# A change to a kernel

A Trainium2 kernel in raw Bass. Each change is traced through the code before it is run; then its result is given, and at the end why.

## The kernel

This version passes the check below. Parts that the changes do not touch are left out, as marked.

~~~python
import concourse.bass as bass
from concourse import mybir
from concourse.alu_op_type import AluOpType as ALU
from contextlib import ExitStack
def flamingo(nc, x, ctx_kv, g_xattn, g_ffn, Wq, bq, Wk, bk, Wv, bv, Wo, bo, w_router, w1, w2, w3, out):
    f32, f32r, i32, bf16 = mybir.dt.float32, mybir.dt.float32r, mybir.dt.int32, mybir.dt.bfloat16
    ACT, AX = mybir.ActivationFunctionType, mybir.AxisListType
    B, SQ, EMB = x.shape
    SK = ctx_kv.shape[2]
    HEADS, HD = 16, EMB // 16
    KC = 3
    KW = SK // KC
    P = 128
    DC = EMB // P
    PAIRS = HEADS // 2
    SKP = SK + 1
    QW = 2 * SQ
    KQ = SKP + QW
    LN_EPS = 1e-5
    ONE_ROW = 96
    NSLOT = 3
    NX = 16
    GB = 4
    NG = B // GB
    NE, _, F = w1.shape
    TOK = B * SQ
    TOP = 2
# ... lines 28 to 31 left out
    EARLY, SNAP = 28, 4
    TW = 64
# ... lines 34 to 40 left out
    with ctx, late:
        def sb(name, shape, dt=f32):
            return ctx.enter_context(nc.sbuf_tensor(name, shape, dt))
        def sem(name):
            return ctx.enter_context(nc.semaphore(name))
# ... lines 46 to 63 left out
        negmax = sb("negmax", [SQ, 2, 2, 4])
# ... lines 65 to 82 left out
        before, ones = sb("before", [SQ, SQ], bf16), sb("ones", [SQ, SQ], bf16)
# ... lines 84 to 86 left out
        taken, taken_c = sb("taken", [1, NE + 1]), sb("taken_c", [1, NE])
        n_cmp = sb("n_cmp", [1, NE, PER_E])
        n_tiles, n_rest, ct_a, ct_b, n_gap = (sb(n, [1, NE]) for n in ("n_tiles", "n_rest", "ct_a", "ct_b", "n_gap"))
        e_cmp, e_mul, e_mul2 = (sb(n, [1, TW, NE]) for n in ("e_cmp", "e_mul", "e_mul2"))
        e_tile, s_tile, w_tile, w_pad = (sb(n, [1, TW]) for n in ("e_tile", "s_tile", "w_tile", "w_pad"))
        e_idx, s_idx, w_idx = (sb(n, [1, TW], i32) for n in ("e_idx", "s_idx", "w_idx"))
# ... lines 93 to 95 left out
        stack = late.enter_context(nc.sbuf_tensor("stack", [ONE_ROW + 1, NSLOT, PAIRS, KQ], f32r))
# ... lines 97 to 101 left out
        ps = ctx.enter_context(nc.psum_tensor("ps", [P, 8, 512], f32))
        WARM = 56
        MAXB, EXPB, PVB, BA, BB_, BC = 0, 2, 4, 5, 6, 7
# ... lines 105 to 108 left out
        s_ctx = [sem(f"s_ctx{n}") for n in range(NSLOT)]
        s_stack = [sem(f"s_stack{n}") for n in range(NSLOT)]
        s_nmrow = [[sem(f"s_nmrow{h}{n}") for n in range(NSLOT)] for h in range(2)]
# ... lines 112 to 120 left out
        s_v_ps, s_v = sem("s_v_ps"), sem("s_v")
        s_max_ps, s_max, s_nm_ps, s_nm_t = (sem(n) for n in ("s_max_ps", "s_max", "s_nm_ps", "s_nm_t"))
# ... lines 123 to 131 left out
        s_slot, s_slots = sem("s_slot"), sem("s_slots")
# ... lines 133 to 135 left out
        s_tot, s_map = sem("s_tot"), sem("s_map")
# ... lines 137 to 141 left out
        s_a, s_b, s_silu, s_h, s_h_ps, s_h_t, s_y_ps, s_y = (sem(f"f_{n}") for n in ("a", "b", "silu", "h", "h_ps", "h_t", "y_ps", "y"))
        FIRST, LAST = -3, B
        SPARE = 32 * DC + 16 * (B - GB * (SNAP + 1))
# ... lines 145 to 150 stand in the diff
            return 16 * TOP * sum(len(UNITS[u]) for u in range(g, n, 2))
        def wait(eng, s, v):
            if v > 0:
# ... lines 154 to 159 stand in the diff
            return xa[:, n % NX, :]
        def bc_e(ap):
            return ap.rearrange("p (b o) -> p b o", o=1).broadcast_to([SQ, GB, NE])
        def bc_b(ap):
            return ap.rearrange("p (o e) -> p o e", o=1).broadcast_to([SQ, GB, NE])
        block = ctx.enter_context(nc.Block())
        @block.sync
        def _(sp):
            def load_ctx(b):
                wait(sp, s_v_ps, KC * (b - NSLOT + 1))
                sp.dma_start(ctx_t[:, b % NSLOT, :, :], ctx_kv[b, :, :].rearrange("(c p) s -> p c s", p=P)).then_inc(s_ctx[b % NSLOT], 16)
            def load_x(g):
                if g >= 4:
                    wait(sp, s_xn2, GB * (g - 3))
                    for n in range(GB):
                        wait(sp, s_x2st[n], 16 * (g - 3))
# ... lines 176 to 185 left out
            def store_x2(b):
                wait(sp, s_st2, b + 1)
# ... lines 188 to 202 left out
            for i in range(FIRST, LAST + 1):
                s, a = live(i + 2), live(i + 3)
                if s is not None:
                    if s < 2:
                        sp.wait_ge(s_split0, 1)
                    wait(sp, s_exp_ps, 12 * (s - NSLOT + 1))
                    wait(sp, s_klo, DC * (s + 1))
                    sp.sem_inc(s_met_sp, 1)
                    wait(sp, s_qlo, s + 1)
                    src, dst = split[:, s % 2, :, :].bitcast(f32), stack[:, place_of(s), :, :].bitcast(f32)
                    for g in range(2 if s == 0 else 4):
                        rows, pr = slice(32 * g, 32 * g + 32), slice(DC * g, DC * g + DC)
                        sp.dma_start(dst[0:32, pr, 0:SKP], src[rows, :, KHI:KHI + SKP]).then_inc(s_stack[s % NSLOT], 16)
                        sp.dma_start(dst[0:32, pr, SKP:KQ], src[rows, :, QHI:QHI + QW]).then_inc(s_stack[s % NSLOT], 16)
                        sp.dma_start(dst[32:64, pr, :], src[rows, :, KLO:KLO + KQ]).then_inc(s_stack[s % NSLOT], 16)
                        sp.dma_start(dst[64:96, pr, :], src[rows, :, KHI:KHI + KQ]).then_inc(s_stack[s % NSLOT], 16)
# ... lines 219 to 243 left out
                if i == LAST - 4:
                    sp.wait_ge(s_map, 1)
                    for g in range(2):
                        sp.wait_ge(s_scat[g], placed(SNAP + 1, g))
                    sp.sem_inc(s_met_sp, 1)
                    for t in range(NI):
                        load_idx(t)
                if i == LAST - 2:
# ... lines 252 to 262 stand in the diff
            store_x2(B - 1)
            store_xn2(B - 1)
            for t in range(TILES):
                sp.wait_ge(s_add[t % NI], 16 * (t // NI + 1))
                sp.sem_inc(s_done, 1)
                if t + NI == EARLY:
                    sp.wait_ge(s_map, 2)
                    for g in range(2):
                        sp.wait_ge(s_scat[g], placed(NU, g))
# ... lines 272 to 275 left out
        def _(gp):
# ... lines 277 to 291 left out
            for n in range(NSLOT):
                gp.memset(stack[ONE_ROW:ONE_ROW + 1, n, :, 0:SKP].bitcast(f32), 1.0).then_inc(s_one, 1)
            gp.wait_ge(s_one, NSLOT)
# ... lines 295 to 298 left out
            def nm_rows(c, half):
                wait(gp, s_nm_t, 2 * c + half + 1)
                wait(gp, s_exp_ps, 12 * (c - NSLOT + 1))
                gp.sem_inc(s_met_gp, 1)
                dst = stack[ONE_ROW:ONE_ROW + 1, place_of(c), 4 * half:4 * half + 4, :].bitcast(f32)
                for h in range(2):
                    gp.dma_start(dst[:, :, SKP + SQ * h:SKP + SQ * h + SQ],
                                 negmax_t[4 * h:4 * h + 4, half, :].bitcast(f32)).then_inc(s_nmrow[half][c % NSLOT], 16)
            def place(u, j, k):
                gp.wait_ge(s_slots, u + 1)
                gp.sem_inc(s_met_gp, 1)
                gp.indirect_dma_start(table, bass.IndirectOffsetOnAxis(ap=slots_i[:, u % 2, GB * k + j:GB * k + j + 1], axis=0),
                                      pay[:, UNITS[u][j], k, :], None).then_inc(s_scat[u % 2], 16)
            def step(i):
# ... lines 313 to 317 left out
                if r is not None:
                    gp.wait_ge(s_rstd2, r + 1)
                    wait(gp, s_xn2_ps, r - GB + 1)
                    gp.sem_inc(s_met_gp, 1)
                    wait(gp, s_xn2st[r % GB], 16 * (r // GB))
                    gp.tensor_scalar(xn2[:, r % GB, :], xrow(r), mv2[:, r % 2, 0:1], rstd2[:, r % 2:r % 2 + 1], ALU.subtract, ALU.mult).then_inc(s_xn2, 1)
# ... lines 324 to 341 left out
                if a is not None:
                    gp.wait_ge(s_q_raw, a + 1)
                    wait(gp, s_qlo, a)
                    if a >= 2:
                        gp.sem_inc(s_met_gp, 1)
                        gp.wait_ge(s_stack[(a - 2) % NSLOT], 256 * ((a - 2) // NSLOT + 1))
# ... lines 348 to 358 left out
                if i == 0:
# ... lines 360 to 362 left out
                    gp.iota(pay[:, :, :, :], pattern=[[SQ, B], [0, TOP], [0, 2]], base=0, channel_multiplier=1).then_inc(s_pay0, 1)
# ... lines 364 to 376 left out
            def gather(t):
                gp.wait_ge(s_idx_in[t % NI], 16 * (t // NI + 1))
                wait(gp, s_xg_ps, t - NXG + 1)
# ... lines 380 to 382 left out
            def add(t):
# ... lines 384 to 388 left out
                gp.indirect_dma_start(out, bass.IndirectOffsetOnAxis(ap=idx[:, t % NI, 0:1], axis=0), y[:, t % NY, :], None,
                                      compute_op=ALU.add).then_inc(s_add[t % NI], 16)
            AHEAD = 4
            for i in range(FIRST, LAST):
                step(i)
            step(LAST)
            for t in range(0, TILES + 1):
                if t + AHEAD == EARLY:
                    gp.wait_ge(s_spare, SPARE)
# ... lines 398 to 405 stand in the diff
        def _(act):
            def load_x(g):
# ... lines 408 to 414 left out
            act.dma_start(gates_in[:, 0:1], g_xattn.rearrange("(a b) -> a b", a=1).broadcast_to([SQ, 1])).then_inc(s_gate, 16)
            act.dma_start(gates_in[:, 1:2], g_ffn.rearrange("(a b) -> a b", a=1).broadcast_to([SQ, 1])).then_inc(s_gate, 16)
# ... lines 417 to 424 left out
            def turned(t):
                act.wait_ge(s_xg_ps, t + 1)
                wait(act, s_b, t - NS + 1)
# ... lines 428 to 433 left out
            def route_exp(u):
                act.wait_ge(s_shift, u + 1)
                act.activation(r_exp[:, :], r_exp[:, :], ACT.Exp).then_inc(s_rexp, 1)
            def value_out(s, ch, bank):
                act.wait_ge(s_v_ps, KC * s + ch + 1)
                if ch == 0:
                    wait(act, s_pv, 4 * (s - NSLOT + 1))
                act.activation(v_sb[:, s % NSLOT, ch, :, 0:HD], ps[0:KW, bank, 0:EMB].rearrange("p (h d) -> p h d", d=HD), ACT.Copy).then_inc(s_v, 1)
# ... lines 442 to 445 left out
            def step(i):
                e, b, c, s, a = (live(i + n) for n in (-1, 0, 1, 2, 3))
                r = i - 2 if 0 <= i - 2 < B - 1 else None
                for k in range(12):
                    if b is not None:
                        g, ch = k // 3, k % 3
                        act.wait_ge(s_exp_ps, 12 * b + k + 1)
                        if ch == 0:
                            wait(act, s_pv, 4 * b + g - 1)
# ... lines 455 to 467 left out
                    if k == 2 and e is not None:
                        act.wait_ge(s_pv, 4 * e + 4)
                        wait(act, s_ot_ps, e)
                        act.activation(pv_t[:, :, :], ps[:, PVB, 0:4 * SQ], ACT.Copy).then_inc(s_pv_t, 1)
                    if k == 3 and a is not None:
                        act.wait_ge(s_xn_ps, a + 1)
                        wait(act, s_q_ps, a)
                        act.activation(xn_t[:, :, :], ps[:, BB_, P:P + DC * SQ], ACT.Copy).then_inc(s_xn_t, 1)
                    if k in ((7, 9) if i == FIRST else (4, 9)) and a is not None:
                        m = k // 9
                        act.wait_ge(s_k_ps, DC * a + m + 1)
                        if a >= 2:
                            act.wait_ge(s_stack[(a - 2) % NSLOT], 256 * ((a - 2) // NSLOT + 1))
                        act.activation(split[:, a % 2, m, KHI:KHI + SK], ps[:, BB_ if m else BC, 0:SK], ACT.Identity, bias=bk_sb[:, m:m + 1]).then_inc(s_khi, 1)
                    if k == 6 and c is not None:
                        negmax_out(c, 0, BA)
                    if k == 6 and a is not None:
                        act.wait_ge(s_q_ps, a + 1)
                        wait(act, s_qhi, a)
# ... lines 487 to 489 left out
                        if i == FIRST:
                            load_out_weights(1)
                            act.dma_start(bo_sb[:, :], bo.rearrange("(a b) -> a b", a=1).broadcast_to([SQ, EMB])).then_inc(s_bo, 16)
                            act.dma_start(wr_sb[:, :], w_router).then_inc(s_wr, 16)
                    if k == 7 and s is not None:
                        value_out(s, 1, BC)
                    if k == 8 and e is not None:
                        act.wait_ge(s_on_ps, e + 1)
                        wait(act, s_o_ps, e)
                        act.activation(o_t[:, :, :], ps[:, BA, 0:DC * SQ], ACT.Copy).then_inc(s_o_t, 1)
                    if k == 10 and r is not None:
# ... lines 501 to 508 stand in the diff
                act.wait_ge(s_nm_ps, 2 * c + half + 1)
                if c > 0:
                    act.wait_ge(s_nmrow[half][(c - 1) % NSLOT], 32 * ((c - 1) // NSLOT + 1))
                act.activation(negmax_t[:, half, :], ps[0:8, bank, 0:SQ], ACT.Copy).then_inc(s_nm_t, 1)
            def stack_first(groups):
# ... lines 514 to 516 left out
                src, dst = split[:, 0, :, :].bitcast(f32), stack[:, place_of(0), :, :].bitcast(f32)
                for g in groups:
                    rows, pr = slice(32 * g, 32 * g + 32), slice(DC * g, DC * g + DC)
                    act.dma_start(dst[0:32, pr, 0:SKP], src[rows, :, KHI:KHI + SKP]).then_inc(s_stack[0], 16)
                    act.dma_start(dst[0:32, pr, SKP:KQ], src[rows, :, QHI:QHI + QW]).then_inc(s_stack[0], 16)
# ... lines 522 to 537 left out
                act.activation(o_t[:, :, :], ps[:, BA, 0:DC * SQ], ACT.Copy).then_inc(s_o_t, 1)
            def norm_turned(r):
                act.wait_ge(s_xn2_ps, r + 1)
# ... lines 541 to 546 stand in the diff
                    wait(act, s_h, t)
                    act.activation(silu[:, :], ps[:, AB, 0:F], ACT.Silu).then_inc(s_silu, 1)
                if t == 0:
                    attention_out(B - 1)
                if t > 0:
                    act.wait_ge(s_h_ps, t)
                    wait(act, s_y_ps, t - 1)
# ... lines 554 to 569 left out
        def _(dve):
            chain = [0]
            def link(ins):
                chain[0] += 1
                ins.then_inc(s_link, 1)
                dve.wait_ge(s_link, chain[0])
            def halve1(g):
                dve.tensor_scalar(half1[:, :], mv1[:, g % 2, :, 1], LN_EPS, -0.5, ALU.add, ALU.mult).then_inc(s_half1, 1)
            def polish1(g):
# ... lines 579 to 581 left out
                dve.scalar_tensor_tensor(out=rstd1[:, g % 2, :], in0=lnt1[:, :], scalar=1.5, in1=lnr1[:, :], op0=ALU.add,
                                         op1=ALU.mult).then_inc(s_rstd1, 1)
                dve.wait_ge(s_rstd1, g + 1)
            def polish2(r):
# ... lines 586 to 588 left out
                dve.scalar_tensor_tensor(out=rstd2[:, r % 2:r % 2 + 1], in0=lnt2[:, :], scalar=1.5, in1=lnr2[:, :], op0=ALU.add,
                                         op1=ALU.mult).then_inc(s_rstd2, 1)
            def route(u, part):
# ... lines 592 to 608 left out
                if part == 1:
# ... lines 610 to 614 left out
                    wait(dve, s_rank, u)
                    dve.tensor_tensor(bothu, r_mask[:, 0, 0:n, :], r_mask[:, 1, 0:n, :], ALU.add).then_inc(s_both, 1)
                if part == 2:
                    wait(dve, s_rexp, u)
# ... lines 619 to 624 left out
                    else:
                        dve.wait_ge(s_cum, u)
                        dve.tensor_tensor(cum[:, u % 2, :], cum[:, (u - 1) % 2, :], r_new[:, :], ALU.add).then_inc(s_cum, 1)
                if part == 3:
                    dve.wait_ge(s_rank, u + 1)
                    bank = BB_ if u < NU - 1 else BA
                    dve.tensor_tensor(r_slot[:, 0:n, :], ps[0:SQ, bank, RK:RK + nn].rearrange("p (b e) -> p b e", e=NE), over_b(e_cap[:, :]),
                                      ALU.add).then_inc(s_slot, 1)
# ... lines 633 to 641 left out
                if part == 5:
                    dve.wait_ge(s_slot, u + 1)
# ... lines 644 to 648 left out
                    wait(dve, s_scat[u % 2], 16 * placed_before(u))
                    dve.tensor_copy(slots_i[:, u % 2, :].rearrange("p (k b) -> p k b", k=TOP)[:, :, 0:n], picked).then_inc(s_slots, 1)
            dve.wait_ge(s_heads, 3)
            link(dve.tensor_reduce(q_mask[:, :], head_rows[:, :].rearrange("p (g h) -> p h g", h=2), axis=AX.X, op=ALU.add))
            dve.tensor_scalar(q_mask[:, :], q_mask[:, :], float(HD) ** -0.5, None, ALU.mult).then_inc(s_msk, 1)
# ... lines 654 to 659 left out
            link(last)
            halve1(0)
            polish1(0)
# ... lines 663 to 670 stand in the diff
                        dve.tensor_scalar(xn[:, :], xrow(a), mv1[:, a // GB % 2, a % GB, 0:1], rstd1[:, a // GB % 2, a % GB:a % GB + 1],
                                          ALU.subtract, ALU.mult).then_inc(s_xn, 1)
                    if k == 4 and e is not None:
# ... lines 674 to 677 left out
                        wait(dve, s_on_ps, e)
                        dve.tensor_tensor(o_nat[:, :].rearrange("p (h d) -> p h d", d=HD), heads[:, :, 0:HD],
                                          rsum[:, :].rearrange("p (h o) -> p h o", o=1).broadcast_to([SQ, HEADS, HD]), ALU.mult).then_inc(s_o_nat, 1)
                    if k == 10 and e is not None:
                        dve.wait_ge(s_o_ps, e + 1)
                        dve.wait_ge(s_xb, e + 1)
                        dve.scalar_tensor_tensor(out=xrow(e), in0=ps[0:SQ, BA, 0:EMB], scalar=tanh_g[:, 0:1], in1=xrow(e),
                                                 op0=ALU.mult, op1=ALU.add).then_inc(s_x2, 1)
                    if k in (5, 10) and a is not None:
                        m = k // 10
                        dve.wait_ge(s_khi, DC * a + m + 1)
                        dve.scalar_tensor_tensor(out=split[:, a % 2, m, KLO:KLO + SK], in0=ps[:, BB_ if m else BC, 0:SK], scalar=bk_sb[:, m:m + 1],
                                                 in1=split[:, a % 2, m, KHI:KHI + SK].bitcast(f32), op0=ALU.add,
                                                 op1=ALU.subtract).then_inc(s_klo, 1)
                    if k % 3 != 2 and c is not None:
                        t = k // 3 * 2 + k % 3
                        half, p4 = t // 4, t % 4
# ... lines 695 to 701 stand in the diff
                    if k == 1 and r is not None:
                        polish2(r)
                    if k == 1 and i % GB == 0 and 1 <= i // GB + 1 < NG:
# ... lines 705 to 717 left out
                                halve1(g)
                    if k == 11 and e is not None:
                        dve.wait_ge(s_st2, e + 1)
# ... lines 721 to 731 stand in the diff
                    if routed is not None and k in (2, 5, 8):
                        if k == 2:
                            dve.wait_ge(s_lg, GB * routed + GB)
                        route(routed, (2, 5, 8).index(k))
                    if routed is not None and k == 11:
                        route(routed, 3)
                    if settled is not None and k in (2, 5):
                        route(settled, 4 if k == 2 else 5)
                if i == -2:
                    dve.wait_ge(s_tanh, 1)
                    dve.wait_ge(s_bo, 16)
                    link(dve.tensor_scalar(bo_gated[:, :], bo_sb[:, :], tanh_g[:, 0:1], None, ALU.mult))
# ... lines 744 to 748 left out
                    dve.scalar_tensor_tensor(out=bo_gated[:, :], in0=ps[0:SQ, BA, 0:EMB], scalar=tanh_g[:, 0:1], in1=bo_gated[:, :],
                                             op0=ALU.mult, op1=ALU.add).then_inc(s_bog, 1)
                if i == 2:
# ... lines 752 to 755 left out
                    dve.tensor_scalar(floors[:, :], iota_c[0:1, 0:PER_E], float(P), P - 0.5, ALU.mult, ALU.add)
                    link(dve.tensor_scalar(thresh[:, :], iota_c[0:1, 0:PER_E], float(P), None, ALU.mult))
            tile_no = iota_c[0:1, 0:TW]
            def counted(bank, col, limits):
                counts = ps[0:1, bank, col:col + NE].rearrange("p (e o) -> p e o", o=1).broadcast_to([1, NE, PER_E])
                link(dve.tensor_tensor(n_cmp[:, :, :], counts, limits[:, :].rearrange("p (o n) -> p o n", o=1).broadcast_to([1, NE, PER_E]), ALU.is_gt))
            def summed(src):
                link(dve.tensor_copy(ct_a[:, :], src[:, :]))
                old, new, d = ct_a, ct_b, 1
                while d < NE:
                    dve.tensor_copy(new[:, 0:d], old[:, 0:d])
# ... lines 767 to 800 stand in the diff
                    dve.wait_ge(s_tot, 2)
                    counted(BC, 0, thresh)
                    link(dve.tensor_reduce(n_tiles[:, :], n_cmp[:, :, :], axis=AX.X, op=ALU.add))
                    link(dve.tensor_scalar(n_tiles[:, :], n_tiles[:, :], 1.0, None, ALU.max))
                    dve.tensor_tensor(n_gap[:, :], taken[:, 1:NE + 1], n_tiles[:, :], ALU.subtract)
                    link(dve.tensor_tensor(n_rest[:, :], n_tiles[:, :], taken[:, 0:NE], ALU.subtract))
                    link(dve.tensor_scalar(n_gap[:, :], n_gap[:, :], float(PER_E), None, ALU.add))
# ... lines 808 to 819 stand in the diff
            def heads_out(e):
                dve.wait_ge(s_ot_ps, e + 1)
                heads = ps[0:SQ, BA, :].rearrange("p (h c) -> p h c", c=32)
# ... lines 823 to 825 left out
                dve.tensor_tensor(o_nat[:, :].rearrange("p (h d) -> p h d", d=HD), heads[:, :, 0:HD],
                                  rsum[:, :].rearrange("p (h o) -> p h o", o=1).broadcast_to([SQ, HEADS, HD]), ALU.mult).then_inc(s_o_nat, 1)
            def residual(e):
                dve.wait_ge(s_o_ps, e + 1)
                dve.wait_ge(s_xb, e + 1)
                dve.scalar_tensor_tensor(out=xrow(e), in0=ps[0:SQ, BA, 0:EMB], scalar=tanh_g[:, 0:1], in1=xrow(e),
                                         op0=ALU.mult, op1=ALU.add).then_inc(s_x2, 1)
# ... lines 833 to 837 left out
                dve.tensor_scalar(half2[:, :], mv2[:, e % 2, 1:2], LN_EPS, -0.5, ALU.add, ALU.mult).then_inc(s_half2, 1)
            def last_norm(r):
# ... lines 840 to 843 left out
                dve.tensor_scalar(xn2[:, r % GB, :], xrow(r), mv2[:, r % 2, 0:1], rstd2[:, r % 2:r % 2 + 1], ALU.subtract, ALU.mult).then_inc(s_xn2_end, 1)
            def take_logits(r):
                dve.wait_ge(s_lg_ps, r + 1)
                dve.tensor_copy(lg[:, r // GB % 2, r % GB, :], ps[0:SQ, BB_, LG:LG + NE]).then_inc(s_lg, 1)
            for i in range(FIRST, LAST):
                step(i)
            polish2(B - 2)
            for t in range(TILES + 1):
                if t == 2:
                    residual(B - 1)
                if t < TILES:
                    dve.wait_ge(s_silu, t + 1)
                    dve.wait_ge(s_b, t + 1)
# ... lines 857 to 863 stand in the diff
                    take_logits(B - 1)
                    dve.wait_ge(s_lg, B)
                    route(NU - 1, 0)
                if t > 0:
# ... lines 868 to 871 left out
                    dve.tensor_scalar(y[:, (t - 1) % NY, :], ps[:, YB, 0:EMB], idx[:, (t - 1) % NI, 1:2].bitcast(f32), None, ALU.mult).then_inc(s_y, 1)
# ... lines 873 to 884 left out
        def _(pe):
# ... lines 886 to 888 left out
            def exps(b, k):
# ... lines 890 to 892 left out
                if k % 6 == 0:
                    pe.wait_ge(s_nmrow[k // 6][b % NSLOT], 32 * (b // NSLOT + 1))
                wait(pe, s_exp, 12 * b + k - 1)
# ... lines 896 to 900 left out
            def values(b, g):
                pe.wait_ge(s_exp, 12 * b + 3 * g + 3)
                if g == 0:
                    if b == 0:
                        pe.wait_ge(s_vpad, 1)
                    pe.wait_ge(s_v, KC * (b + 1))
                    wait(pe, s_pv_t, b)
                for ch in range(KC):
                    for j in range(4):
                        head = 8 * (j // 2) + 2 * g + j % 2
                        last = pe.matmul(ps[32 * j:32 * j + 32, PVB, SQ * g:SQ * g + SQ], v_sb[:, b % NSLOT, ch, head, :],
                                         probs[:, g % 2, ch, SQ * j:SQ * j + SQ], start=(ch == 0), stop=(ch == KC - 1))
                last.then_inc(s_pv, 1)
# ... lines 914 to 922 stand in the diff
                for n in range(DC):
                    last = pe.matmul(ps[0:KW, bank, 0:EMB], ctx_t[:, s % NSLOT, n, KW * ch:KW * ch + KW], wv_sb[:, n, :], start=(n == 0), stop=(n == DC - 1))
                last.then_inc(s_v_ps, 1)
            def key_proj(a, m, bank):
                for n in range(DC):
                    last = pe.matmul(ps[:, bank, 0:SK], wk_sb[:, n, P * m:P * m + P], ctx_t[:, a % NSLOT, n, :], start=(n == 0), stop=(n == DC - 1))
                last.then_inc(s_k_ps, 1)
            def negmax_turn(c, half, bank):
                pe.wait_ge(s_max, 8 * c + 4 * half + 4)
                pe.transpose(ps[0:8, bank, 0:SQ], negmax[:, half, :, :].rearrange("p a b -> p (a b)"), ident[0:SQ, 0:SQ]).then_inc(s_nm_ps, 1)
# ... lines 933 to 955 left out
                        last = pe.matmul(ps[0:SQ, bank, RK + NE * j:RK + NE * j + NE], ones[:, :], cum[:, (u - 1) % 2, :], start=False, stop=(j == n - 1))
                last.then_inc(s_rank, 1)
# ... lines 958 to 964 stand in the diff
                    if k == 1 and e is not None:
                        values(e, 3)
# ... lines 967 to 970 left out
                    if k == 0 and s is not None:
# ... lines 972 to 975 left out
                        elif i <= 1:
                            pe.wait_ge(s_nm_t, 2 * i + 1)
                        else:
                            pe.wait_ge(s_x2, i - 1)
                        value_proj(s, 0, BA)
# ... lines 981 to 988 stand in the diff
                            negmax_turn(b, 1, BB_)
                        if a is not None:
                            pe.wait_ge(s_xn, a + 1)
                            for m in range(DC):
                                last = pe.transpose(ps[:, BB_, P + SQ * m:P + SQ * m + SQ], xn[:, P * m:P * m + P], ident[0:SQ, 0:SQ])
                            last.then_inc(s_xn_ps, 1)
                    if k == (6 if i == FIRST else 2) and a is not None:
                        if c is not None:
                            pe.wait_ge(s_v, KC * c + 3)
# ... lines 998 to 1001 left out
                        pe.wait_ge(s_ctx[a % NSLOT], 16 * (a // NSLOT + 1))
                        key_proj(a, 0, BC)
                    if k == 3 and e is not None:
                        if s is not None:
                            pe.wait_ge(s_v, KC * s + 1)
# ... lines 1007 to 1021 left out
                    if k == 5 and c is not None:
                        if e is not None:
                            pe.wait_ge(s_o_nat, e + 1)
                        else:
                            pe.wait_ge(s_v, KC * s + 1)
                        negmax_turn(c, 0, BA)
                    if k == 6 and s is not None:
                        if a is not None:
                            pe.wait_ge(s_klo, DC * a + 1)
                        else:
                            pe.wait_ge(s_v, KC * c + 3)
                        value_proj(s, 1, BC)
                    if k == 7 and e is not None:
                        if c is not None:
                            pe.wait_ge(s_nm_t, 2 * c + 1)
# ... lines 1037 to 1040 left out
                    if k == 8 and a is not None:
                        pe.wait_ge(s_q_raw, a + 1)
                        key_proj(a, 1, BB_)
                    if k == 9 and r is not None:
                        if s is not None:
                            pe.wait_ge(s_v, KC * s + 2)
                        elif c is not None:
                            pe.wait_ge(s_v, KC * c + 3)
# ... lines 1049 to 1054 stand in the diff
                            pe.wait_ge(s_wo, 64)
                        pe.wait_ge(s_o_t, e + 1)
                        for n in range(DC):
                            last = pe.matmul(ps[0:SQ, BA, 0:EMB], o_t[:, n, :], wo_sb[:, n, :], start=(n == 0), stop=(n == DC - 1))
                        last.then_inc(s_o_ps, 1)
                    if k == 10 and i == B - 1:
                        pe.wait_ge(s_max, 8 * B)
                        turn_rows(0)
                    if k == 11 and s is not None:
                        if r is not None:
                            pe.wait_ge(s_xn2_t, r + 1)
                        else:
                            pe.wait_ge(s_v, KC * s + 2)
                        value_proj(s, 2, BC)
                    if k == 11 and r is not None:
                        if a is not None:
                            pe.wait_ge(s_klo, DC * a + 2)
                        elif b is not None:
                            pe.wait_ge(s_nm_t, 2 * b + 2)
                        else:
                            pe.wait_ge(s_lg, i - 2)
# ... lines 1076 to 1082 stand in the diff
                    for m in range(DC):
                        last = pe.transpose(ps[:, 0, NE * m:NE * m + NE], wr_sb[:, P * m:P * m + P], ident[0:NE, 0:NE])
                    last.then_inc(s_wr_ps, 1)
                    pe.wait_ge(s_bvb, 1)
                    pe.wait_ge(s_wo, 64)
                    pe.wait_ge(s_v, 1)
# ... lines 1089 to 1091 left out
            def turn_rows(t):
                pe.wait_ge(s_xg[t % NXG], 16 * (t // NXG + 1))
                wait(pe, s_xg_t, t)
# ... lines 1095 to 1117 left out
            def total():
                pe.wait_ge(s_cum, NU)
                pe.matmul(ps[0:1, BC, 0:NE], ones[:, 0:1], cum[:, (NU - 1) % 2, :], start=True, stop=True).then_inc(s_tot, 1)
            pe.wait_ge(s_map, 1)
# ... lines 1122 to 1128 left out
            for t in range(TILES + 1):
                o, m, x1 = t - 1, t, t + 1
                e_o = e_m
                if m < TILES:
# ... lines 1133 to 1136 left out
                    wait(pe, s_silu, m)
                    inner(m, (w1_sb[:, 0], w1_sb[:, 1]), AB, e_m, s_a)
                if o >= 0:
                    pe.wait_ge(s_h, o + 1)
                    wait(pe, s_h_t, o)
# ... lines 1142 to 1159 left out
                if m < TILES:
                    wait(pe, s_h, m)
                    inner(m, (w3_lo, w3_hi), BB, e_m, s_b)
                if t == 0:
                    pe.wait_ge(s_xn2_t, B - 2)
                    pe.wait_ge(s_xn2, B - 1)
                    turn2(B - 2, BC)
# ... lines 1167 to 1172 stand in the diff
                    pe.wait_ge(s_lg, B - 1)
                    logits(B - 1, BB_, LG)
                if o >= 0:
# ... lines 1176 to 1179 left out
                    wait(pe, s_y, o)
# ... lines 1181 to 1205 left out
~~~

## The check

Each version is built for the chip and then run in the instruction-level simulator with its race detector on. The run must end, and the outputs must be finite and agree with the reference within bounds. A version can fail by a data race, a semaphore race, a deadlock, NaN or inf, wrong values, a read of memory that it has not written, or a refusal by the build. The simulator fills memory that was never written with NaN and refuses most reads of bytes that still belong to an earlier tile.

## Change 1, to the kernel above

~~~diff
--- before.py
+++ after.py
@@ -145,6 +145,12 @@
         LG, RK, CT = 384, 400, 440
         UNITS = [list(range(n, n + GB)) for n in range(0, B, GB)]
         NU = len(UNITS)
+        def routed_in(i):
+            if i == B - 1:
+                return NU - 2
+            return (i - 6) // GB if i >= 6 and (i - 6) % GB == 0 and (i - 6) // GB < NU - 2 else None
+        def settled_in(i):
+            return (i - 7) // GB if i >= 7 and (i - 7) % GB == 0 and (i - 7) // GB < NU - 2 else None
         def placed_before(u):
             return TOP * sum(len(UNITS[n]) for n in range(u % 2, u, 2))
         def placed(n, g):
@@ -154,6 +160,8 @@
                 eng.wait_ge(s, v)
         def place_of(n):
             return (n - B) % NSLOT
+        def max_banks(c, t):
+            return (BB_, BC) if c == B - 1 and t in (3, 5) else (MAXB, MAXB + 1)
         def live(n):
             return n if 0 <= n < B else None
         def xrow(n):
@@ -252,11 +260,11 @@
                     sp.wait_ge(s_exp_ps, 12 * (B - 2))
                     sp.sem_inc(s_met_sp, 1)
                     sp.wait_ge(s_stack[(B - 1) % NSLOT], 256 * ((B - 1) // NSLOT + 1))
-                    sp.wait_ge(s_nmrow[1][(B - 2) % NSLOT], 32 * ((B - 2) // NSLOT + 1))
+                if i == LAST - 1:
+                    sp.wait_ge(s_nmrow[0][(B - 1) % NSLOT], 32 * ((B - 1) // NSLOT + 1))
                     sp.dma_start(w3_hi[:, :, :], w3[:, P:2 * P, :].rearrange("e p f -> p e f")).then_inc(s_w13, 16)
                     load_w2(0)
-                if i == LAST - 1:
-                    sp.wait_ge(s_nmrow[0][(B - 1) % NSLOT], 32 * ((B - 1) // NSLOT + 1))
+                    sp.wait_ge(s_nmrow[1][(B - 1) % NSLOT], 32 * ((B - 1) // NSLOT + 1))
                     for c in range(1, FC):
                         load_w2(c)
             store_xn2(B - 2)
@@ -398,8 +406,8 @@
                     stored(B)
                 if t + AHEAD < TILES:
                     gather(t + AHEAD)
-                if t < 2 * GB * TOP:
-                    place(NU - 2 + t // (GB * TOP), t % (GB * TOP) // TOP, t % TOP)
+                if 0 <= t - 1 < 2 * GB * TOP:
+                    place(NU - 2 + (t - 1) // (GB * TOP), (t - 1) % (GB * TOP) // TOP, (t - 1) % TOP)
                 if t > 0:
                     add(t - 1)
         @block.scalar
@@ -501,8 +509,8 @@
                         act.wait_ge(s_xn2_ps, r + 1)
                         wait(act, s_lg_ps, r - GB + 1)
                         act.activation(xn2_t[:, r % GB, :, :], ps[:, BC, 0:DC * SQ], ACT.Copy).then_inc(s_xn2_t, 1)
-                    if k == 10 and i >= 6 and (i - 6) % GB == 0 and (i - 6) // GB < NU - 1:
-                        route_exp((i - 6) // GB)
+                    if k == 10 and routed_in(i) is not None and i < B - 1:
+                        route_exp(routed_in(i))
                     if k == 10 and i == B - 1:
                         turned(0)
             def negmax_out(c, half, bank):
@@ -541,6 +549,7 @@
                 act.wait_ge(s_lg_ps, r - GB + 1)
                 act.activation(xn2_t[:, r % GB, :, :], ps[:, BC, 0:DC * SQ], ACT.Copy).then_inc(s_xn2_t, 1)
             root2(B - 2)
+            route_exp(NU - 2)
             for t in range(TILES + 1):
                 if t < TILES:
                     act.wait_ge(s_a, t + 1)
@@ -663,8 +672,8 @@
             def step(i):
                 e, c, a = live(i - 1), live(i + 1), live(i + 3)
                 r = i - 2 if 0 <= i - 2 < B - 1 else None
-                routed = (i - 6) // GB if i >= 6 and (i - 6) % GB == 0 and (i - 6) // GB < NU - 1 else None
-                settled = (i - 7) // GB if i >= 7 and (i - 7) % GB == 0 and (i - 7) // GB < NU - 1 else None
+                routed = routed_in(i)
+                settled = settled_in(i)
                 for k in range(12):
                     if k == 0 and a is not None:
                         wait(dve, s_xn_ps, a)
@@ -695,7 +704,8 @@
                         dve.wait_ge(s_max_ps, 8 * c + t + 1)
                         if p4 == 0:
                             wait(dve, s_nm_ps, 2 * c + half - 1)
-                        dve.tensor_reduce(negmax[:, half, :, p4], ps[0:SQ, MAXB:MAXB + 2, 0:SK], axis=AX.X, op=ALU.max, negate=True).then_inc(s_max, 1)
+                        m1, m2 = max_banks(c, t)
+                        dve.tensor_reduce(negmax[:, half, :, p4], ps[0:SQ, m1:m2 + 1, 0:SK], axis=AX.X, op=ALU.max, negate=True).then_inc(s_max, 1)
                     if k == 10 and e is not None:
                         dve.wait_ge(s_x2, e + 1)
                         dve.bn_stats(st2[:, :], xrow(e)).then_inc(s_st2, 1)
@@ -721,11 +731,11 @@
                         wait(dve, s_xn2, e - 1)
                         link(dve.bn_aggr(mv2[:, e % 2, :], st2[:, :]))
                         dve.tensor_scalar(half2[:, :], mv2[:, e % 2, 1:2], LN_EPS, -0.5, ALU.add, ALU.mult).then_inc(s_half2, 1)
-                    if k == 11 and i == GB * SNAP + 8:
+                    if k == 11 and i == GB * SNAP + 7:
                         dve.wait_ge(s_tot, 1)
                         counted(BB_, CT, floors)
-                    if i == GB * SNAP + 9 and k in (2, 5, 8):
-                        early_map((2, 5, 8).index(k))
+                    if i in (GB * SNAP + 8, GB * SNAP + 9) and k in (2, 5, 8):
+                        early_map(3 * (i - GB * SNAP - 8) + (2, 5, 8).index(k))
                     if k == 11 and r is not None:
                         dve.wait_ge(s_lg_ps, r + 1)
                         dve.tensor_copy(lg[:, r // GB % 2, r % GB, :], ps[0:SQ, BB_, LG:LG + NE]).then_inc(s_lg, 1)
@@ -767,34 +777,40 @@
                     link(dve.tensor_tensor(new[:, d:NE], old[:, d:NE], old[:, 0:NE - d], ALU.add))
                     old, new, d = new, old, 2 * d
                 return old
-            def over_t(ap):
-                return ap.rearrange("p (o e) -> p o e", o=1).broadcast_to([1, TW, NE])
-            def owners(ends):
-                link(dve.tensor_tensor(e_cmp[:, :, :], over_t(ends), tile_no.rearrange("p (t o) -> p t o", o=1).broadcast_to([1, TW, NE]), ALU.is_le))
-                dve.tensor_reduce(e_tile[:, :], e_cmp[:, :, :], axis=AX.X, op=ALU.add)
-            def weighed(gaps, sizes):
-                dve.tensor_tensor(e_mul[:, :, :], e_cmp[:, :, :], over_t(gaps), ALU.mult)
-                link(dve.tensor_tensor(e_mul2[:, :, :], e_cmp[:, :, :], over_t(sizes), ALU.mult))
-                dve.tensor_reduce(s_tile[:, :], e_mul[:, :, :], axis=AX.X, op=ALU.add)
-                link(dve.tensor_reduce(w_tile[:, :], e_mul2[:, :, :], axis=AX.X, op=ALU.add))
+            def over_t(ap, n):
+                return ap.rearrange("p (o e) -> p o e", o=1).broadcast_to([1, n, NE])
+            def owners(ends, n):
+                link(dve.tensor_tensor(e_cmp[:, 0:n, :], over_t(ends, n), tile_no[:, 0:n].rearrange("p (t o) -> p t o", o=1).broadcast_to([1, n, NE]), ALU.is_le))
+                dve.tensor_reduce(e_tile[:, 0:n], e_cmp[:, 0:n, :], axis=AX.X, op=ALU.add)
+            def shifted(gaps, n):
+                link(dve.tensor_tensor(e_mul[:, 0:n, :], e_cmp[:, 0:n, :], over_t(gaps, n), ALU.mult))
+                link(dve.tensor_reduce(s_tile[:, 0:n], e_mul[:, 0:n, :], axis=AX.X, op=ALU.add))
+            def behind(sizes, n):
+                link(dve.tensor_tensor(e_mul2[:, 0:n, :], e_cmp[:, 0:n, :], over_t(sizes, n), ALU.mult))
+                link(dve.tensor_reduce(w_tile[:, 0:n], e_mul2[:, 0:n, :], axis=AX.X, op=ALU.add))
             def early_map(part):
+                n = EARLY
                 if part == 0:
                     link(dve.tensor_reduce(n_tiles[:, :], n_cmp[:, :, :], axis=AX.X, op=ALU.add))
                     full = summed(n_tiles)
                     link(dve.tensor_scalar(taken_c[:, :], full[:, :], float(EARLY), None, ALU.min))
+                if part == 1:
                     dve.memset(taken[:, NE:NE + 1], 0.0)
                     dve.tensor_copy(taken[:, 0:1], taken_c[:, 0:1])
                     link(dve.tensor_tensor(taken[:, 1:NE], taken_c[:, 1:NE], taken_c[:, 0:NE - 1], ALU.subtract))
                     link(dve.tensor_scalar(n_gap[:, :], taken[:, 0:NE], -1.0, float(PER_E), ALU.mult, ALU.add))
-                if part == 1:
-                    owners(taken_c[:, :])
-                    weighed(n_gap[:, :], taken[:, 0:NE])
                 if part == 2:
-                    dve.tensor_copy(e_idx[:, 0:EARLY], e_tile[:, 0:EARLY])
-                    link(dve.tensor_tensor(s_tile[:, :], s_tile[:, :], tile_no, ALU.add))
-                    link(dve.tensor_scalar(w_tile[:, :], w_tile[:, :], 1.0, None, ALU.max))
-                    dve.tensor_copy(s_idx[:, 0:EARLY], s_tile[:, 0:EARLY])
-                    dve.tensor_copy(w_idx[:, 0:EARLY], w_tile[:, 0:EARLY]).then_inc(s_map, 1)
+                    owners(taken_c[:, :], n)
+                if part == 3:
+                    shifted(n_gap[:, :], n)
+                if part == 4:
+                    behind(taken[:, 0:NE], n)
+                if part == 5:
+                    dve.tensor_copy(e_idx[:, 0:n], e_tile[:, 0:n])
+                    link(dve.tensor_tensor(s_tile[:, 0:n], s_tile[:, 0:n], tile_no[:, 0:n], ALU.add))
+                    link(dve.tensor_scalar(w_tile[:, 0:n], w_tile[:, 0:n], 1.0, None, ALU.max))
+                    dve.tensor_copy(s_idx[:, 0:n], s_tile[:, 0:n])
+                    dve.tensor_copy(w_idx[:, 0:n], w_tile[:, 0:n]).then_inc(s_map, 1)
             def late_map(part):
                 rest = TILES - EARLY
                 if part == 0:
@@ -808,12 +824,13 @@
                 if part == 1:
                     ends = summed(n_rest)
                     dve.tensor_scalar(w_pad[:, :], tile_no, ends[:, NE - 1:NE], 0.0, ALU.subtract, ALU.max)
-                    owners(ends[:, :])
+                    owners(ends[:, :], rest)
                 if part == 2:
-                    weighed(n_gap[:, :], n_rest[:, :])
-                    link(dve.tensor_scalar(e_tile[:, :], e_tile[:, :], float(NE - 1), None, ALU.min))
-                    link(dve.scalar_tensor_tensor(out=s_tile[:, :], in0=s_tile[:, :], scalar=taken[:, 0:1], in1=tile_no, op0=ALU.add, op1=ALU.add))
-                    link(dve.scalar_tensor_tensor(out=w_tile[:, :], in0=w_tile[:, :], scalar=float(EARLY), in1=w_pad[:, :], op0=ALU.add, op1=ALU.add))
+                    shifted(n_gap[:, :], rest)
+                    behind(n_rest[:, :], rest)
+                    link(dve.tensor_scalar(e_tile[:, 0:rest], e_tile[:, 0:rest], float(NE - 1), None, ALU.min))
+                    link(dve.scalar_tensor_tensor(out=s_tile[:, 0:rest], in0=s_tile[:, 0:rest], scalar=taken[:, 0:1], in1=tile_no[:, 0:rest], op0=ALU.add, op1=ALU.add))
+                    link(dve.scalar_tensor_tensor(out=w_tile[:, 0:rest], in0=w_tile[:, 0:rest], scalar=float(EARLY), in1=w_pad[:, 0:rest], op0=ALU.add, op1=ALU.add))
                     dve.tensor_copy(e_idx[:, EARLY:TILES], e_tile[:, 0:rest])
                     dve.tensor_copy(s_idx[:, EARLY:TILES], s_tile[:, 0:rest])
                     dve.tensor_copy(w_idx[:, EARLY:TILES], w_tile[:, 0:rest]).then_inc(s_map, 1)
@@ -857,7 +874,9 @@
                     wait(dve, s_h_ps, t)
                     dve.tensor_tensor(h[:, 0:F], silu[:, :], ps[:, BB, 0:F], ALU.mult).then_inc(s_h, 1)
                 if t == 0:
+                    route(NU - 2, 4)
                     heads_out(B - 1)
+                    route(NU - 2, 5)
                 if t == 2:
                     take_logits(B - 2)
                 if t == 3:
@@ -914,9 +933,15 @@
             def maxes(c, t):
                 if t == 0:
                     pe.wait_ge(s_stack[c % NSLOT], 256 * (c // NSLOT + 1))
-                wait(pe, s_max, 8 * c + t)
+                if c == B - 1 and t in (3, 4, 5, 6):
+                    if t == 3:
+                        pe.wait_ge(s_v, KC * B)
+                        pe.wait_ge(s_nm_t, 2 * B - 2)
+                    pe.wait_ge(s_max, 8 * c + t - 1)
+                else:
+                    wait(pe, s_max, 8 * c + t)
                 for h in range(2):
-                    last = pe.matmul(ps[0:SQ, MAXB + h, 0:SKP], stack[0:ONE_ROW, place_of(c), t, SKP + SQ * h:SKP + SQ * h + SQ],
+                    last = pe.matmul(ps[0:SQ, max_banks(c, t)[h], 0:SKP], stack[0:ONE_ROW, place_of(c), t, SKP + SQ * h:SKP + SQ * h + SQ],
                                      stack[0:ONE_ROW, place_of(c), t, 0:SKP], start=True, stop=True)
                 last.then_inc(s_max_ps, 1)
             def value_proj(s, ch, bank):
@@ -958,7 +983,7 @@
             def step(i):
                 e, b, c, s, a = (live(i + n) for n in (-1, 0, 1, 2, 3))
                 r = i - 2 if 0 <= i - 2 < B - 1 else None
-                routed = (i - 6) // GB if i >= 6 and (i - 6) % GB == 0 and (i - 6) // GB < NU - 1 else None
+                routed = routed_in(i)
                 for k in range(12):
                     if b is not None:
                         exps(b, k)
@@ -981,8 +1006,8 @@
                     if k == 1 and (a is not None or b is not None):
                         if i >= 3:
                             pe.wait_ge(s_lg, i - 2)
-                            if i >= 7 and (i - 7) % GB == 0 and (i - 7) // GB < NU - 1:
-                                pe.wait_ge(s_slot, (i - 7) // GB + 1)
+                            if settled_in(i) is not None:
+                                pe.wait_ge(s_slot, settled_in(i) + 1)
                         elif i >= -2:
                             pe.wait_ge(s_klo, 2 * (i + 3))
                         if b is not None:
@@ -1049,6 +1074,8 @@
                         else:
                             pe.wait_ge(s_xn2_t, r)
                         pe.wait_ge(s_xn2, r + 1)
+                        if i == B - 2:
+                            pe.wait_ge(s_max, 8 * (B - 1) + 6)
                         turn2(r, BC)
                     if k == 9 and e is not None:
                         if e == 0:
@@ -1076,7 +1103,7 @@
                         if routed is not None:
                             ranks(routed, BB_)
                         logits(r, BB_, LG)
-                        if i == GB * SNAP + 8:
+                        if i == GB * SNAP + 7:
                             pe.matmul(ps[0:1, BB_, CT:CT + NE], ones[:, 0:1], cum[:, SNAP % 2, :], start=True, stop=True).then_inc(s_tot, 1)
                 if i == -2:
                     pe.wait_ge(s_wr, 16)
@@ -1167,6 +1194,7 @@
                     attention_out(B - 1)
                 if t == 1:
                     out_turned(B - 1)
+                    pe.wait_ge(s_slot, NU - 1)
                     pe.wait_ge(s_lg, B - 2)
                     logits(B - 2, BB_, LG)
                 if t == 3:
~~~

### Trace

1. The hunks, in diff order.
- Helpers: `routed_in`, `settled_in` reschedule unit NU-2; `max_banks` gives banks 6 and 7 (`BB_`, `BC`) to c = B-1, t = 3 and 5.
- SP: the `w3_hi` load and `load_w2(0)` move from i = LAST-2 to LAST-1; the wait on `s_nmrow[1][(B-2)%NSLOT]` goes; one on `s_nmrow[1][(B-1)%NSLOT]` arrives.
- GP: the last 16 `place` calls move one tile later.
- ACT: `route_exp(NU-2)` moves after `root2(B-2)`.
- DVE: `routed`/`settled` helpers; reduce from `max_banks`; `counted` at i = 23; `early_map` in six parts over i = 24, 25; map tiles sliced to EARLY or rest; `route(NU-2, 4/5)` at t = 0.
- PE: `maxes` waits; `settled_in` wait at k = 1; a `s_max` wait before `turn2` at i = B-2; CT matmul at i = 23; `s_slot` wait at t = 1.

2. B is not printed. The constants (GB=4, SNAP=4, EARLY=28, map loads at LAST-4) fit B = 32, NU = 8, used as the example. Old routed: i = 6, 10, …, 30 for u = 0..6. New: i = 6..26 for u = 0..5, and i = 31 for u = 6. Settled: i = 7..27 for u = 0..5. Unit 6 settles at tile 0, and unit 7 stays in the tile loop. Each unit is routed and settled once, in order.

3. Max banks. With c = 31 the step is i = 30: b = 30, e = 29, r = 28, while s = 32 and a = 33 are dead. So no `value_proj`, `key_proj` or xn transpose writes banks 6 and 7 in this step. Printed writers there are `negmax_turn(b, 1, BB_)` at k=1, `turn2(r, BC)` at k=9 and logits at k=11.
Could ACT still be reading bank 6 or 7 when t=3 writes? `pe.wait_ge(s_nm_t, 2 * B - 2)` is 62 = 2*30+1+1, the copy of negmax(30, half 1). `pe.wait_ge(s_v, KC * B)` covers `value_out(31, 2, BC)`. The preceding `value_proj(31, 2, BC)` waited for `s_xn2_t`, so the previous BC transpose is read too. DVE's logits read of step 29 is covered by `s_lg >= i-2 = 28` at k=1.

4. Reuse among the maxes, base 8c = 248. t=3 waits 250 and its banks are free by step 3. t=4 waits 251, so t=2 has left banks 0 and 1. t=5 waits 252, so t=3 has left 6 and 7. t=6 waits 253, so t=4 has left 0 and 1. t=7 keeps 255, so t=6 is read. `turn2(28, BC)` then waits 254, so t=5 is read; logits into BB_ follow on the same PE queue. DVE reads `ps[0:SQ, 6:8, 0:SK]`, two adjacent banks, the same shape as 0:2. Every bank handover has a semaphore.

5. Could t=3's waits hang? PE reaches it at k=4, after `exps(30, 4)`. ACT's copy for negmax half 1 must precede exp 6, because `exps(b, 6)` waits for `s_nmrow[1]`. The exact k of this copy and of the one for value chunk 2 lies in left-out lines; the `s_v` wait at PE k=2 in ordinary steps puts the value copy early. No printed line shows a cycle. The 254 wait needs only DVE's k=7 work, fed by PE's k=7.

6. CT matmul at i=23 reads `cum[:, 0]`, unit 4. That is written by route(4, 2) at DVE i=22, k=8. Is PE ordered after it? At i=23, k=1, `settled_in(23)` = 16//4 = 4, so PE waits `s_slot >= 5`. That increment is route(4, 3) at k=11 of step 22, later on DVE, whose queue is strict FIFO by the Trainium skill (TensorE page). Unit 6 rewrites `cum[0]` only at i=31. DVE's `counted` precedes the `lg` copy at k=11 of step 23; PE's k=1 at i=24 waits `s_lg >= 22`, which is r=21, that very copy. Bank 6 is thus read before the next write. The snapshot holds the same unit as before.

7. `early_map`: parts 0–2 at i=24, 3–5 at i=25. No route part falls on 24 or 25. Part 2 writes `e_cmp[0:28]` with a link, then `e_tile`; parts 3 and 4 read exactly `e_cmp[0:28]` and link the tiles; part 5 reads `[0:28]`. `s_map` still rises at i=25, k=8. The unlinked `e_tile` reduce is followed by several linked instructions before its read, so the VectorE page's stale same-engine read does not arise.

8. `late_map`: rest = TILES-EARLY, and `e_cmp`, `s_tile`, `w_tile`, `w_pad` and `tile_no` are all cut to the same rest. `w_pad` is written whole. Final copies read `0:rest`. Nothing unwritten is read, and the operands remain [1, n, NE] SBUF patterns within TW = 64.

9. SP. Does dropping `s_nmrow[1][30]` lose an order? ACT's `negmax_out(31, 0)` is at k=6, after `s_exp_ps >= 12*30+7`; PE's `exps(30, 6)` waited for `s_nmrow[1][30%3]`. So `s_nmrow[0][31]`, fed from that copy, implies the removed wait. The `s_exp_ps` and `s_stack` waits remain earlier. The new wait is 32*(31//3+1) = 352 on slot 1: c = 1, 4, …, 31 makes 11 uses of 32, the final value. It needs GP's rows for c=31, reached at step 31 before the tile loop; GP's `s_xn2st` wait for r=29 needs the store of row 25, long issued. No cycle appears, and the loads only start later.

10. Unit 6 at i=31. DVE k=2 waits `s_lg >= 28`, already reached. Part 2 waits `s_rexp` 6. ACT's `route_exp(6)` waits `s_shift` 7, given in DVE's step 31, and stands before ACT's first Silu. DVE's t=0 work waits `s_silu` before `route(6, 4)`, so the exponent is done. PE `ranks(6, BB_)` at k=11 reads `cum[1]`, unit 5. DVE part 3 waits `s_rank` 7 and reads bank 6.
May PE overwrite bank 6 first? The old guard at i=31, k=1 went; the next printed BB_ writer after step 31 is `logits(B - 2, BB_, LG)` at t=1, now behind `pe.wait_ge(s_slot, NU - 1)` = 7. The tile banks AB, BB and YB are defined in left-out lines.

11. Shared routing buffers: `route(NU-1, 0)` runs at t=3, after `route(6, 5)` at t=0 on the same DVE queue. `lg` slot 0 has no later writer.

12. GP: at t=1, `place(6, 0, 0)` waits `s_slots` 7, given at DVE t=0. That needs no trip past t=0, and gather(4) was issued at GP t=0, so nothing waits on GP t=1. Trips t=1..8 are unit 6, t=9..16 unit 7; the `EARLY` wait at t=24 is later. SP's full `s_scat` wait at t = 28-NI blocks no index below 28, so gather(20) at GP t=16 has its index. No cycle.

13. Weighing: the riskiest new access is the t=3/t=5 max in banks 6 and 7, closed by the `s_v`, `s_nm_t` and `s_max` waits on both sides. Second is the late rank read in bank 6, closed by `s_slot` at t=1. No fault followed from the printed lines; what remains is left-out placement. The forecast is a pass.

Verdict before the run: it passes the check (chance of passing: 82 in 100).

### Result

The version passed the check.

## Why change 1 passed

A near version read memory that it had not written, or went out of bounds:

~~~text
RuntimeError: Attempt to read data for sbuf tensor e_tile (id: 89) accessed memory that's partially uninitialized
~~~

From that version to this one:

~~~diff
--- before.py
+++ after.py
@@ -829,7 +829,7 @@
                     shifted(n_gap[:, :], rest)
                     behind(n_rest[:, :], rest)
-                    link(dve.tensor_scalar(e_tile[:, :], e_tile[:, :], float(NE - 1), None, ALU.min))
-                    link(dve.scalar_tensor_tensor(out=s_tile[:, :], in0=s_tile[:, :], scalar=taken[:, 0:1], in1=tile_no, op0=ALU.add, op1=ALU.add))
-                    link(dve.scalar_tensor_tensor(out=w_tile[:, :], in0=w_tile[:, :], scalar=float(EARLY), in1=w_pad[:, :], op0=ALU.add, op1=ALU.add))
+                    link(dve.tensor_scalar(e_tile[:, 0:rest], e_tile[:, 0:rest], float(NE - 1), None, ALU.min))
+                    link(dve.scalar_tensor_tensor(out=s_tile[:, 0:rest], in0=s_tile[:, 0:rest], scalar=taken[:, 0:1], in1=tile_no[:, 0:rest], op0=ALU.add, op1=ALU.add))
+                    link(dve.scalar_tensor_tensor(out=w_tile[:, 0:rest], in0=w_tile[:, 0:rest], scalar=float(EARLY), in1=w_pad[:, 0:rest], op0=ALU.add, op1=ALU.add))
                     dve.tensor_copy(e_idx[:, EARLY:TILES], e_tile[:, 0:rest])
                     dve.tensor_copy(s_idx[:, EARLY:TILES], s_tile[:, 0:rest])
~~~

The easiest place to break is the narrowing of the expert map. Before the change `owners` reduced into `e_tile[:, :]`, so all TW = 64 columns were written, and full-width arithmetic in `late_map` had written bytes to read. After it, `owners(ends, n)` writes only `e_tile[:, 0:n]`: 28 columns from `owners(taken_c[:, :], n)` and `rest` from `owners(ends[:, :], rest)`. Every later read must therefore stop at the same width.

The line that keeps this right is `link(dve.tensor_scalar(e_tile[:, 0:rest], e_tile[:, 0:rest], float(NE - 1), None, ALU.min))`. The near version took that minimum over `e_tile[:, :]`. Its message, "sbuf tensor e_tile ... partially uninitialized", fits exactly that read: among the differing lines only this one touches `e_tile`. It also shows that `rest` lies below 64, though TILES is not printed. The `s_tile` line had the same full-width form and would likely have failed next; `w_tile` likewise (not run).

The deciding rule, that reading unwritten memory fails, comes from the check and the message. The columns past `rest` never reach `e_idx`, so the near version would likely have been harmless on a chip (not run).

The moved banks also hold: the `s_v`, `s_nm_t` and `s_max` waits bracket the new maxes in `BB_` and `BC`.

The trace in hindsight. The forecast was right. Step 8 decided the risk that the near version exposes: it found `e_cmp`, `s_tile`, `w_tile`, `w_pad` and `tile_no` cut to the same `rest`, noted that `w_pad` is written whole, and concluded that nothing unwritten is read. It did not name `e_tile`, the tile in the message. Step 7 did the same at 28 columns.

The recounts hold: 250 to 253 and 254 for the maxes of c = 31, 352 for the row semaphores, `s_slot` 5 at step 23 and 7 at t = 1.

B = 32 in step 2 is a fit, not a printed value. Steps 5, 9, 10 and 12 lean partly on left-out placement: the value copy, the GP row copies, the tile banks and the index loads. The pass settles those doubts for the simulator only.

To carry over. When a change narrows the writes of a scratch tile to a prefix, check every later read of that tile, in-place arithmetic included, against the widest prefix written so far.
